# A change to a kernel

A Trainium2 kernel in raw Bass. Each change is traced through the code before it is run; then its result is given, and at the end why.

## The inputs

From the reference program:

~~~python
kernel_name = 'mk_decoder_preln_d1_seqx_r4_38d478'
~~~

The reference program's inputs, by name, type and shape:

~~~text
x: float32 [4, 512, 512]
ctx_1024: float32 [4, 512, 256]
L0_attn_W_DKV_w: float32 [128, 512]
L0_attn_W_DKV_b: float32 [128]
L0_attn_W_UK_w: float32 [2048, 128]
L0_attn_W_UK_b: float32 [2048]
L0_attn_W_UV_w: float32 [2048, 128]
L0_attn_W_UV_b: float32 [2048]
L0_attn_W_KR_w: float32 [64, 128]
L0_attn_W_KR_b: float32 [64]
L0_attn_W_DQ_w: float32 [384, 512]
L0_attn_W_DQ_b: float32 [384]
L0_attn_W_UQ_w: float32 [2048, 384]
L0_attn_W_UQ_b: float32 [2048]
L0_attn_W_QR_w: float32 [64, 128]
L0_attn_W_QR_b: float32 [64]
L0_attn_W_O_w: float32 [512, 2048]
L0_attn_W_O_b: float32 [512]
L0_xattn_Wq: float32 [128, 256]
L0_xattn_bq: float32 [128]
L0_xattn_Wk: float32 [128, 256]
L0_xattn_bk: float32 [128]
L0_ffn_router_w: float32 [8, 512]
L0_ffn_wg: float32 [8, 512, 352]
L0_ffn_wu: float32 [8, 512, 352]
L0_ffn_wd: float32 [8, 352, 512]
L0_ffn_sg: float32 [512, 704]
L0_ffn_su: float32 [512, 704]
L0_ffn_sd: float32 [704, 512]
~~~

## The kernel

This version passes the check below. Parts that the changes do not touch are left out, as marked.

~~~python
from contextlib import ExitStack
import concourse.bass as bass
from concourse import mybir
from concourse.alu_op_type import AluOpType as ALU
ACT = mybir.ActivationFunctionType
AX = mybir.AxisListType
F32 = mybir.dt.float32
F32R = mybir.dt.float32r
U32 = mybir.dt.uint32
I32 = mybir.dt.int32
P = 128
B, S, D = 4, 512, 512
QT = S // P
TT = B * QT
KD = D // P
H, DH = 16, 128
# ... lines 17 to 19 left out
KC = C // P
E, EH, NSH = 8, 352, 2
NE = E + NSH
KH = 3
HW = [128, 128, EH - 256]
EW = KD * 2 * EH + KH * D
LEAST = 2
SLOT_TILES = 2 * TT + E * LEAST
LN_EPS = 1e-5
# ... lines 29 to 32 left out
UNITS = H * B
# ... lines 34 to 37 left out
def decoder_kernel(nc, x, proj_w, proj_b, heads_w, uq_b, uv_b, o_b, ctx_t, qk_w, qk_b,
# ... lines 39 to 43 left out
    with ExitStack() as life:
        def sb(name, shape, dt=F32, stack=life):
            return stack.enter_context(nc.sbuf_tensor(name, shape, dt))
        def sem(name):
            return life.enter_context(nc.semaphore(name))
# ... lines 49 to 69 stand in the diff
        ob_cols = sb("ob_cols", [P, KD], F32, latents)
        ob_wide = pack[:, 0:KD * P]
        ob_row = pack[:, KD * P:KD * P + D]
        early = ExitStack()
        projw_raw = sb("projw_raw", [P, KD, D], F32, early)
# ... lines 75 to 79 left out
        mid = ExitStack()
        qT = sb("qT", [P, 2, 2, S], F32R, mid)
        probs = sb("probs", [P, QT, S], F32, mid)
        pT = sb("pT", [P, 2, 2, QT, S], F32R, mid)
        mixT = sb("mixT", [P, 2, 2, 2, S], F32R, mid)
# ... lines 85 to 90 stand in the diff
        qkw = sb("qkw", [P, 2, KC, 2 * P], F32R, late)
        qkb = sb("qkb", [P, 2], F32, late)
        qk3 = sb("qk3", [P, 2, 2, S], F32R, late)
        probs3 = sb("probs3", [P, QT, S], F32, late)
        pT3 = sb("pT3", [P, 2, 2, QT, S], F32R, late)
        xnT3 = sb("xnT3", [P, 2, 2, KD, S], F32R, late)
# ... lines 97 to 109 stand in the diff
        hidT = sb("hidT", [P, 2, KH, P], F32R, last)
        y_out = sb("y_out", [P, D], F32, last)
        picked = sb("picked", [P, 2, 2, D], F32, last)
        tri = sb("tri", [P, P], F32, last)
        ones4 = sb("ones4", [P, P], F32, last)
        grid_i = sb("grid_i", [P, 2, TT, E], I32, last)
        (logit, gate, pick, pick0, pick1, expert_no, tile_floor, rank, sum_a,
         sum_b) = (sb(f"grid{i}", [P, TT, E], F32, last) for i in range(10))
        top = sb("top", [P, TT, 8], F32, last)
        topi = sb("topi", [P, TT, 8], U32, last)
        topf = sb("topf", [P, TT, 8], F32, last)
        col16 = sb("col16", [P, TT], F32, last)
        col16b = sb("col16b", [P, TT], F32, last)
# ... lines 123 to 132 left out
        bank = [life.enter_context(nc.psum_tensor(f"bank{i}", [P, D], F32)) for i in range(8)]
        def trio(stage):
            return sem(f"{stage}_product"), sem(f"{stage}_high"), sem(f"{stage}_split")
        projw_loaded = sem("projw_loaded")
        bias_loaded = sem("bias_loaded")
        x_loaded = [sem(f"x_loaded{b}") for b in range(B)]
        ident_zero = sem("ident_zero")
        ident_ready = sem("ident_ready")
        var_ready = sem("var_ready")
        rstd_ready = sem("rstd_ready")
        vec_step = sem("vec_step")
# ... lines 144 to 152 left out
        obias_added = sem("obias_added")
# ... lines 154 to 156 left out
        att_product, att_high, att_split = trio("att")
# ... lines 158 to 164 left out
        out_added = sem("out_added")
        mixw_loaded = sem("mixw_loaded")
        ctx_loaded = [sem("ctx_loaded0"), sem("ctx_loaded1")]
# ... lines 168 to 170 left out
        norm3_ready = sem("norm3_ready")
        mix_product, mix_high, mix_split = trio("mix")
        scores3_ready = sem("scores3_ready")
        negmax3_ready = sem("negmax3_ready")
        exp3_done = sem("exp3_done")
        rowinv3_ready = sem("rowinv3_ready")
        probs3_ready = sem("probs3_ready")
        mixed_ready = sem("mixed_ready")
        mixed_added = sem("mixed_added")
        rout_loaded = sem("rout_loaded")
# ... lines 181 to 187 stand in the diff
        grids_ready = sem("grids_ready")
        picks_ready = sem("picks_ready")
        ranks_ready = sem("ranks_ready")
        slots_ready = sem("slots_ready")
        zero_ready = sem("zero_ready")
        zeroed = sem("zeroed")
        scattered = sem("scattered")
        ew_loaded = sem("ew_loaded")
        ew_high = sem("ew_high")
# ... lines 197 to 211 left out
        def mm3(pe, acc, lhs, rhs, first, final):
            pe.matmul(acc, lhs[1], rhs[0], start=first, stop=False)
            pe.matmul(acc, lhs[0], rhs[1], start=False, stop=False)
            return pe.matmul(acc, lhs[0], rhs[0], start=False, stop=final)
        def both(t, *index):
            return t[(slice(None), 0) + index], t[(slice(None), 1) + index]
        def f32(ap):
            return ap.bitcast(F32)
        ALL = slice(None)
        splits, count = {}, 0
# ... lines 222 to 242 left out
        def projections(rows_turned, latent, turned_latent, fold_first):
            for t in range(QT):
                rows_turned(0, t)
            for b in range(B):
# ... lines 247 to 251 left out
                        rows_turned(b + 1, m - 2)
                turned_latent(b)
                if b + 1 < B:
                    for t in range(2, QT):
                        rows_turned(b + 1, t)
# ... lines 257 to 262 stand in the diff
            with eng.Fori(0, UNITS // LAP - 2) as lap:
                for u in range(LAP, 2 * LAP):
                    iteration(u, lap)
            for u in range(UNITS - LAP, UNITS + 3):
                iteration(u, 0)
        def hold(eng, s, value):
            if not isinstance(value, int) or value > 0:
                eng.wait_ge(s, value)
# ... lines 271 to 294 left out
        def _(sp):
            def load_x(b):
                sp.dma_start(resid[:, QT * b:QT * (b + 1), :], xv[:, QT * b:QT * (b + 1), :]).then_inc(x_loaded[b], 16)
            def load_head(h):
                sp.dma_start(pack[:], heads_w[h]).then_inc(pack_loaded, 16)
            load_x(0)
            for dst, src in ((projb, proj_b), (uqb, uq_b), (uvb, uv_b), (ob_cols, o_b)):
                sp.dma_start(dst[:], src).then_inc(bias_loaded, 16)
# ... lines 303 to 305 left out
            sp.wait_ge(fold_product, 2)
            load_head(1)
            sp.wait_ge(fold_product, 4)
            load_head(2)
            sp.wait_ge(zero_ready, 1)
            def lap(pair, another=True):
                sp.wait_ge(att_product, splits["F", 4, 0] + PER_LAP * (pair - 1))
                load_head(2 * pair + 1)
                with sp.Fori((pair - 1) * FILL, (pair - 1) * FILL + FILL) as i:
                    sp.dma_start(sorted_dram[bass.ds(i * P, P), :], zero_rows[:]).then_inc(zeroed, 16)
                if another:
                    sp.wait_ge(att_product, splits["F", 6, 0] + PER_LAP * (pair - 1))
                    load_head(2 * pair + 2)
# ... lines 319 to 334 stand in the diff
            def sorted_rows(n):
                return sorted_dram[bass.ds((n - TT) * P, P), :]
            sp.wait_ge(norm4_ready, TT)
            load_rows(0, xn4[:, 0, :])
            with sp.Fori(1, TT) as n:
                load_rows(n, xn4[:, bass.ds(n, 1), :].rearrange("p o d -> p (o d)"))
            sp.wait_ge(slots_ready, 1)
            sp.wait_ge(scattered, 16 * 2 * TT)
# ... lines 343 to 346 left out
            load_rows(stop, xn4[:, 0, :])
            with sp.Fori(1, TT) as t:
                load_rows(stop + t, xn4[:, bass.ds(t, 1), :].rearrange("p o d -> p (o d)"))
            sp.wait_ge(stored, 16 * TT)
# ... lines 351 to 360 stand in the diff
            pool.wait_ge(ident_zero, 1)
            pool.affine_select(out=ident[:], in_=ident[:], compare_op=ALU.not_equal, fill=1.0, base=0,
                               pattern=[[-1, P]], channel_multiplier=1).then_inc(ident_ready, 1)
            for b in range(B):
                inverse_std()
            def iteration(u, lap):
                for s in range(QT):
                    if has(u + 1):
# ... lines 369 to 371 left out
                        pool.tensor_scalar(probs[:, s, :], probs[:, s, :], rowinv[:, n % 8:n % 8 + 1], None,
                                           ALU.mult).then_inc(probs_ready, 1)
                    if outs_of(u, s) and outs_of(u, s)[0] >= (LAPS - 1) * B and u >= UNITS - LAP:
# ... lines 375 to 377 left out
                        pool.wait_ge(out_added, QT * bb + i + 1)
                        pool.tensor_tensor(resid[:, t, :], resid[:, t, :], ob_row, ALU.add).then_inc(obias_added, 1)
            laps(pool, iteration)
            def ctx_low(b):
# ... lines 382 to 398 stand in the diff
                for k in range(KH):
                    o = KD * 2 * EH + k * D
                    pool.dma_start(ew_raw[0:HW[k], o:o + D], down_w[pos, k * P:k * P + HW[k], :]).then_inc(ew_loaded, 16)
            def expert_low(pos):
                pool.wait_ge(ew_high, 2 * pos + 2)
                for rws, c0, c1 in ((P, 0, EW - D), (HW[2], EW - D, EW)):
# ... lines 405 to 420 stand in the diff
            pool.wait_ge(zeroed, 16 * FILL * (LAPS - 1))
            pool.wait_ge(norm4_ready, TT)
            for t in range(TT):
                for c in range(2):
                    pool.indirect_dma_start(sorted_dram, bass.IndirectOffsetOnAxis(ap=choice_row[:, c, t:t + 1], axis=0),
                                            xn4[:, t, :], None).then_inc(scattered, 16)
# ... lines 427 to 433 left out
            def store_out(t):
                pool.wait_ge(combined, t + 1)
                pool.dma_start(ov[:, t, :], resid[:, t, :]).then_inc(stored, 16)
# ... lines 437 to 446 left out
        def _(act):
            def copy(dst, src, scale=1.0):
                return act.activation(dst, src, ACT.Copy, scale=scale)
# ... lines 450 to 455 left out
            copy(projw[:, 0, :, :], projw_raw[:]).then_inc(projw_high, 1)
            def rows_high(b, t):
                act.wait_ge(proj_product, proj_no["rows", b, t])
                copy(xnT1[:, b % 2, 0, :, t * P:(t + 1) * P],
                     bank[t % 2][:].rearrange("p (k c) -> p k c", k=KD)).then_inc(proj_high, 1)
            def latent_high(b, m):
                cols = slice(b * S, (b + 1) * S)
                act.wait_ge(proj_product, proj_no["latent", b, m])
                dst = ckvT[:, 0, cols] if m == 0 else cqT[:, 0, m - 1, cols]
                act.activation(dst, bank[2 + m][:], ACT.Identity, bias=projb[:, m:m + 1]).then_inc(proj_high, 1)
            def turned_part(b):
                act.wait_ge(turned, 2 * b + 1)
                copy(ckv[:, b, 0, :, :], bank[6][:].rearrange("p (k c) -> p k c", k=QT)).then_inc(turned_high, 1)
            def fold_first(j):
                for i, kind in enumerate("MN"):
                    act.wait_ge(fold_product, 2 * j + i + 1)
                    fold_high_part(kind, j, 0, bank[6 + i]).then_inc(fold_high, 1)
            act.wait_ge(bias_loaded, 16 * 4)
            projections(rows_high, latent_high, turned_part, fold_first)
            def iteration(u, lap):
                tiles = lap * (QT * LAP)
                for s in range(QT):
                    if has(u):
                        act.wait_ge(att_product, split_no("T", u, s, lap))
# ... lines 480 to 486 left out
                    if s == 2 and has(u + 2):
                        q = u + 2
                        act.wait_ge(att_product, split_no("Q", q, 0, lap))
                        act.activation(qT[:, q % 2, 0, :], bank[4][:], ACT.Identity,
                                       bias=qb_now[:, q % 2:q % 2 + 1]).then_inc(att_high, 1)
                    if s == 3 and fold_of(u):
                        kind, j = fold_of(u)
                        act.wait_ge(att_product, split_no("F", u, 0, lap))
                        fold_high_part(kind, j, (u // LAP + lap + 1) % 2, bank[4]).then_inc(att_high, 1)
                    if s == 3 and has(u - 1):
                        v = u - 1
                        act.wait_ge(att_product, split_no("V", v, 0, lap))
# ... lines 499 to 547 stand in the diff
            def silu(n):
                act.wait_ge(gu_ready, n + 1)
                act.activation(silu_g[:], bank[0][:, 0:EH], ACT.Silu).then_inc(silu_done, 1)
            def hid_part(n):
                act.wait_ge(hidT_product, n + 1)
                for k, rws in ((slice(0, 2), P), (slice(2, 3), HW[2])):
                    copy(hidT[0:rws, 0, k, :],
                         bank[2][0:rws, k.start * P:k.stop * P].rearrange("p (k c) -> p k c", c=P)).then_inc(hidT_high, 1)
            def take_routed(n):
                act.wait_ge(y_ready, n + 1)
                act.wait_ge(routed_stored, (n - TT + 1) * 16)
                copy(y_out[:], bank[3][:]).then_inc(y_taken, 1)
# ... lines 560 to 566 left out
            def unit(n, slot, last_slot, stage, tile, last_stage, last_tile, opens=None, more=True):
# ... lines 568 to 573 left out
                if opens is not None and not (isinstance(opens, int) and opens == NE - 1):
                    if last_stage != "routed":
                        act.wait_ge(y_ready, n)
                    expert_high(opens + 1)
# ... lines 578 to 584 stand in the diff
            step, norms = [0], [0]
            def own(op):
# ... lines 587 to 606 stand in the diff
                return dve.scalar_tensor_tensor(dst, src, bias, f32(hi), ALU.add, ALU.subtract)
            def fold_low_part(kind, h, j, slot, src):
                if kind == "M":
                    dve.tensor_scalar(qb_now[:, j:j + 1], src[:, QC:QC + 1], SCALE, None, ALU.mult)
                    dve.tensor_tensor(ob_cols[:], ob_cols[:], src[:, QC + 1:QC + 1 + KD], ALU.add)
# ... lines 612 to 620 left out
            def latent_low(b, m):
                cols = slice(b * S, (b + 1) * S)
                dve.wait_ge(proj_high, proj_no["latent", b, m])
                hi, lo = (ckvT[:, i, cols] if m == 0 else cqT[:, i, m - 1, cols] for i in range(2))
                low_bias(lo, bank[2 + m][:], projb[:, m:m + 1], hi).then_inc(proj_split, 1)
# ... lines 626 to 628 left out
            def fold_first(j):
                for i, kind in enumerate("MN"):
                    dve.wait_ge(fold_high, 2 * j + i + 1)
                    fold_low_part(kind, j, j, 0, bank[6 + i]).then_inc(fold_split, 1)
# ... lines 633 to 636 left out
            low(projw[:, 1, :, :], projw_raw[:], projw[:, 0, :, :]).then_inc(projw_split, 1)
            projections(rows_low, latent_low, turned_part, fold_first)
            def invert(n, lap):
                dve.wait_ge(exp_done, n + 1 + lap * (QT * LAP))
                dve.reciprocal(rowinv[:, n % 8:n % 8 + 1], rowsum[:, n % 8:n % 8 + 1]).then_inc(rowinv_ready, 1)
            def iteration(u, lap):
                tiles = lap * (QT * LAP)
                q, v = u + 2, u - 1
                for s in range(QT):
# ... lines 646 to 648 left out
                    if has(u + 1):
                        dve.wait_ge(scores_ready, n + 1 + tiles)
                        dve.tensor_reduce(negmax[:, n % 8:n % 8 + 1], bank[s % 2][:], AX.X, ALU.max,
                                          negate=True).then_inc(negmax_ready, 1)
# ... lines 653 to 656 left out
                    if s == 2 and has(q):
                        dve.wait_ge(att_high, split_no("Q", q, 0, lap))
                        low_bias(qT[:, q % 2, 1, :], bank[4][:], qb_now[:, q % 2:q % 2 + 1], qT[:, q % 2, 0, :]).then_inc(att_split, 1)
                    if s == 3 and fold_of(u):
                        kind, j = fold_of(u)
                        dve.wait_ge(att_high, split_no("F", u, 0, lap))
                        fold_low_part(kind, None, j, (u // LAP + lap + 1) % 2, bank[4]).then_inc(att_split, 1)
# ... lines 664 to 671 left out
                    if outs_of(u, s):
                        bb, i = outs_of(u, s)
                        m = QT * bb + i
                        t = QT * (bb % B) + i
                        dve.wait_ge(out_ready, m + 1 + lap * (QT * LAP // 2))
                        dve.tensor_tensor(resid[:, t, :], resid[:, t, :], bank[6 + m % 2][:], ALU.add).then_inc(out_added, 1)
                    if s == 3 and has(v):
# ... lines 679 to 729 stand in the diff
                return row.unsqueeze(1).to_broadcast([P, TT, E])
            def then(op):
                dve.wait_ge(vec_step, own(op))
            dve.wait_ge(grids_ready, 2)
# ... lines 734 to 740 stand in the diff
            then(dve.tensor_reduce(col16[:], gate[:], AX.X, ALU.add))
            then(dve.reciprocal(col16b[:], col16[:]))
            then(dve.tensor_tensor(gate[:], gate[:], wide(col16b[:]), ALU.mult))
            for t in range(TT):
                n = own(dve.max(top[:, t, :], gate[:, t, :]))
            dve.wait_ge(vec_step, n)
            for t in range(TT):
                n = own(dve.max_index(topi[:, t, :], top[:, t, :], gate[:, t, :]))
            dve.wait_ge(vec_step, n)
# ... lines 750 to 752 left out
            dve.tensor_tensor(pick[:], pick0[:], pick1[:], ALU.add).then_inc(picks_ready, 1)
# ... lines 754 to 777 left out
            ends, _ = running(ends_a, ends_b, None, E)
# ... lines 779 to 792 left out
            def x_low(n):
                dve.wait_ge(x_high, n + 1)
                low(xT[:, 1], bank[4][:].rearrange("p (k c) -> p k c", k=KD), xT[:, 0]).then_inc(x_split, 1)
            def hidden(n):
                dve.wait_ge(silu_done, n + 1)
                dve.tensor_tensor(hid[:], silu_g[:], bank[1][:, 0:EH], ALU.mult).then_inc(hid_ready, 1)
# ... lines 799 to 832 left out
        def _(pe):
# ... lines 834 to 862 left out
            def turn(b):
                pe.wait_ge(proj_split, proj_no["latent", b, 0])
                if b < 2:
                    pe.wait_ge(fold_split, 2 * b + 2)
                if b:
                    pe.wait_ge(turned_high, b)
                    pe.wait_ge(turned_low, b)
                for part in range(2):
                    for t in range(QT):
                        c = b * S + t * P
                        op = pe.transpose(bank[6 + part][:, t * P:(t + 1) * P], f32(ckvT[:, part, c:c + P]), ident[:])
                    op.then_inc(turned, 1)
# ... lines 875 to 888 left out
            def iteration(u, lap):
# ... lines 890 to 892 left out
                if has(u + 1):
                    pe.wait_ge(att_split, split_no("Q", u + 1, 0, lap))
                for s in range(QT):
                    if has(u + 1):
                        n = QT * (u + 1) + s
                        hold(pe, exp_done, n - 1 + tiles)
                        mm3(pe, bank[s % 2][:], both(qT[:, (u + 1) % 2], slice(s * P, (s + 1) * P)),
                            both(ckvT, slice(b_s * S, (b_s + 1) * S)), True, True).then_inc(scores_ready, 1)
                    if has(u):
# ... lines 902 to 907 left out
                        op.then_inc(att_product, 1)
                    if has(q) and s in (0, 2):
                        if s == 0:
# ... lines 911 to 914 left out
                            elif q:
                                pe.wait_ge(att_split, split_no("Q", q - 1, 0, lap))
# ... lines 917 to 919 left out
                        if s == 2:
                            op.then_inc(att_product, 1)
                    if s == 3 and fold_of(u):
                        kind, j = fold_of(u)
                        h = 2 * (u // LAP + lap + 1) + j
                        pe.wait_ge(att_split, split_no("Q", q, 0, lap))
                        pe.wait_ge(pack_loaded, 16 * h + 16)
                        fold(kind, h, bank[4]).then_inc(att_product, 1)
                    if s == 3 and u == UNITS - LAP:
                        pe.wait_ge(att_split, split_no("Q", q, 0, lap))
# ... lines 930 to 934 left out
                    if has(v):
# ... lines 936 to 940 left out
                        if s == QT - 1:
                            op.then_inc(att_product, 1)
                    if outs_of(u, s):
# ... lines 944 to 946 left out
                        hold(pe, out_added, m - 1 + lap * (QT * LAP // 2))
                        slot = (bb // B + lap) % 2
                        for j in range(2):
                            op = mm3(pe, bank[6 + m % 2][:], both(mixT[:, bb % 2, j], slice(i * P, (i + 1) * P)),
# ... lines 951 to 1034 stand in the diff
                hold(pe, x_split, n)
                for k in range(KD):
                    op = pe.transpose(bank[4][:, k * P:(k + 1) * P], rows[:, k * P:(k + 1) * P], ident[:])
                op.then_inc(x_product, 1)
            def gate_up(n, slot):
# ... lines 1040 to 1052 left out
            def down(n, slot):
                pe.wait_ge(hidT_split, 2 * n + 2)
                hold(pe, y_taken, n)
                for k in range(KH):
                    o = KD * 2 * EH + k * D
                    rws = HW[k]
# ... lines 1059 to 1109 left out
        "router_w": tiles(f["router_w"].T),
# ... lines 1111 to 1120 left out
~~~

## The check

Each version is built for the chip and then run in the instruction-level simulator with its race detector on. The run must end, and the outputs must be finite and agree with the reference within bounds. A version can fail by a data race, a semaphore race, a deadlock, NaN or inf, wrong values, a read of memory that it has not written, or a refusal by the build. The simulator fills memory that was never written with NaN and refuses most reads of bytes that still belong to an earlier tile.

## Change 1, to the kernel above

~~~diff
--- before.py
+++ after.py
@@ -49,21 +49,23 @@
         resid = sb("resid", [P, TT, D])
         ident = sb("ident", [P, P])
         zero_rows = sb("zero_rows", [P, D])
-        stats = sb("stats", [P, QT, 6])
-        moments = sb("moments", [P, QT, 2])
-        rstd = sb("rstd", [P, QT])
-        vareps = sb("vareps", [P, QT])
+        stats = sb("stats", [P, 2, QT, 6])
+        moments = sb("moments", [P, 2, QT, 2])
+        rstd = sb("rstd", [P, 2, QT])
+        vareps = sb("vareps", [P, 2, QT])
         neg_half = sb("neg_half", [P, QT])
+        routw_raw = sb("routw_raw", [P, KD, E])
+        routw = sb("routw", [P, 2, KD, E], F32R)
         negmax = sb("negmax", [P, 8])
         rowsum = sb("rowsum", [P, 8])
         rowinv = sb("rowinv", [P, 8])
         latents = ExitStack()
         ckvT = sb("ckvT", [P, 2, B * S], F32R, latents)
         ckv = sb("ckv", [P, B, 2, QT, KVC], F32R, latents)
+        n_sb = sb("n_sb", [P, 2, 2, 2, D], F32R, latents)
         cqT = sb("cqT", [P, 2, KQ, B * S], F32R, latents)
         pack = sb("pack", [P, PACK], F32, latents)
         m_sb = sb("m_sb", [P, 2, 2, QC], F32R, latents)
-        n_sb = sb("n_sb", [P, 2, 2, 2, D], F32R, latents)
         qb_now = sb("qb_now", [P, 2], F32, latents)
         uqb = sb("uqb", [P, H], F32, latents)
         uvb = sb("uvb", [P, H], F32, latents)
@@ -85,6 +87,8 @@
         mid.close()
         latents.close()
         late = ExitStack()
+        xn4 = sb("xn4", [P, TT, D], F32, late)
+        xT4 = sb("xT4", [P, 2, 2, KD, P], F32R, late)
         ctx_raw = sb("ctx_raw", [P, 2, KC, S], F32, late)
         ctxT = sb("ctxT", [P, 2, KC, S], F32R, late)
         qkw_raw = sb("qkw_raw", [P, KC, 2 * P], F32, late)
@@ -97,13 +101,11 @@
         xn3 = sb("xn3", [P, QT, D], F32, late)
         late.close()
         last = ExitStack()
-        xn4 = sb("xn4", [P, TT, D], F32, last)
-        xT4 = sb("xT4", [P, 2, 2, KD, P], F32R, last)
+        last.enter_context(nc.sbuf_tensor("xn4_kept", [P, TT, D], F32))
+        last.enter_context(nc.sbuf_tensor("xT4_kept", [P, 2, 2, KD, P], F32R))
         xT = xT4[:, 0]
         ew_raw = sb("ew_raw", [P, EW], F32, last)
         ew = sb("ew", [P, 2, 2, EW], F32R, last)
-        routw_raw = sb("routw_raw", [P, KD, E], F32, last)
-        routw = sb("routw", [P, 2, KD, E], F32R, last)
         rows = sb("rows", [P, D], F32, last)
         silu_g = sb("silu_g", [P, EH], F32, last)
         hid = sb("hid", [P, EH], F32, last)
@@ -181,7 +183,6 @@
         rout_high = sem("rout_high")
         rout_split = sem("rout_split")
         norm4_ready = sem("norm4_ready")
-        ln4_product, ln4_high, ln4_split = trio("ln4")
         logits_ready = sem("logits_ready")
         gate_shift = sem("gate_shift")
         gate_exp = sem("gate_exp")
@@ -257,6 +258,93 @@
         proj_no = {}
         projections(lambda b, t: proj_no.update({("rows", b, t): len(proj_no) + 1}),
                     lambda b, m: proj_no.update({("latent", b, m): len(proj_no) + 1}), lambda b: None, lambda j: None)
+        def mixing(context, project, score, invert, turn, stats3, var3, center3, rows3, mix, add, var4, center4, rows4):
+            context(0)
+            project(0)
+            context(1)
+            for s in range(QT):
+                score(0, s)
+                stats3(0, s)
+                invert(0, s)
+            var3(0)
+            turn(0, 0)
+            turn(0, 1)
+            for s in range(QT):
+                center3(0, s)
+                if s < 2:
+                    turn(0, 2 + s)
+            for s in range(QT):
+                rows3(0, s)
+            for b in range(B):
+                ahead, behind = b + 1 < B, b > 0
+                if ahead:
+                    project(b + 1)
+                    if b + 2 < B:
+                        context(b + 2)
+                mix(b, 0)
+                if ahead:
+                    score(b + 1, 0)
+                    stats3(b + 1, 0)
+                    stats3(b + 1, 1)
+                    invert(b + 1, 0)
+                    score(b + 1, 1)
+                if behind:
+                    center4(b - 1, 0)
+                    center4(b - 1, 1)
+                    rows4(b - 1, 0)
+                if ahead:
+                    invert(b + 1, 1)
+                add(b, 0)
+                mix(b, 1)
+                if behind:
+                    rows4(b - 1, 1)
+                if ahead:
+                    score(b + 1, 2)
+                    stats3(b + 1, 2)
+                    stats3(b + 1, 3)
+                    var3(b + 1)
+                    invert(b + 1, 2)
+                    score(b + 1, 3)
+                if behind:
+                    center4(b - 1, 2)
+                    center4(b - 1, 3)
+                    rows4(b - 1, 2)
+                if ahead:
+                    invert(b + 1, 3)
+                add(b, 1)
+                mix(b, 2)
+                if behind:
+                    rows4(b - 1, 3)
+                if ahead:
+                    turn(b + 1, 0)
+                    center3(b + 1, 0)
+                    center3(b + 1, 1)
+                    turn(b + 1, 1)
+                    rows3(b + 1, 0)
+                    rows3(b + 1, 1)
+                add(b, 2)
+                mix(b, 3)
+                if ahead:
+                    turn(b + 1, 2)
+                    center3(b + 1, 2)
+                    center3(b + 1, 3)
+                    turn(b + 1, 3)
+                    rows3(b + 1, 2)
+                    rows3(b + 1, 3)
+                add(b, 3)
+                var4(b)
+            for s in range(QT):
+                center4(B - 1, s)
+                rows4(B - 1, s)
+        def none(*_):
+            pass
+        mix_no = {}
+        def count_mix(kind):
+            return lambda *step: mix_no.update({(kind,) + step: len(mix_no) + 1})
+        mixing(none, lambda b: [count_mix("project")(b, i) for i in range(2)], none, none, count_mix("turn"), none, none,
+               none, count_mix("rows3"), none, none, none, none, count_mix("rows4"))
+        def split_bank(n):
+            return bank[2 + n % 3]
         def laps(eng, iteration):
             for u in range(-2, LAP):
                 iteration(u, 0)
@@ -319,16 +407,14 @@
             with sp.Fori(1, LAPS - 1) as pair:
                 lap(pair)
             lap(LAPS - 1, another=False)
-            sp.wait_ge(obias_added, TT)
-            sp.wait_ge(out_added, QT * UNITS // 2)
+            sp.wait_ge(att_product, splits["Q", UNITS - 1, 0])
             sp.dma_start(qkw_raw[:], qk_w).then_inc(mixw_loaded, 16)
             sp.dma_start(qkb[:], qk_b).then_inc(mixw_loaded, 16)
+            sp.dma_start(routw_raw[:], router_w).then_inc(rout_loaded, 16)
             for b in range(B):
                 if b >= 2:
                     sp.wait_ge(ctx_split, b - 1)
                 sp.dma_start(ctx_raw[:, b % 2, :, :], ctx_t[:, :, b * S:(b + 1) * S]).then_inc(ctx_loaded[b % 2], 16)
-            sp.wait_ge(mixed_added, TT)
-            sp.dma_start(routw_raw[:], router_w).then_inc(rout_loaded, 16)
             def load_rows(n, src):
                 hold(sp, x_product, n)
                 sp.dma_start(rows[:], src).then_inc(rows_loaded, 16)
@@ -351,10 +437,10 @@
         @block.gpsimd
         def _(pool):
             norms = [0]
-            def inverse_std():
+            def inverse_std(which=0):
                 norms[0] += 1
                 pool.wait_ge(var_ready, norms[0])
-                pool.tensor_tensor(rstd[:], vareps[:], neg_half[:], ALU.pow).then_inc(rstd_ready, 1)
+                pool.tensor_tensor(rstd[:, which], vareps[:, which], neg_half[:], ALU.pow).then_inc(rstd_ready, 1)
             pool.memset(zero_rows[:], 0.0).then_inc(zero_ready, 1)
             pool.memset(neg_half[:], -0.5)
             pool.memset(ident[:], 0.0).then_inc(ident_zero, 1)
@@ -382,17 +468,16 @@
                 pool.wait_ge(ctx_high, b + 1)
                 pool.tensor_tensor(ctxT[:, 1, :, :], ctx_raw[:, b % 2, :, :], f32(ctxT[:, 0, :, :]),
                                    ALU.subtract).then_inc(ctx_split, 1)
-            def probs_tile(n):
+            def probs_tile(b, s):
+                n = QT * b + s
                 pool.wait_ge(rowinv3_ready, n + 1)
-                pool.tensor_scalar(probs3[:, n % QT, :], probs3[:, n % QT, :], rowinv[:, n % 8:n % 8 + 1], None,
+                pool.tensor_scalar(probs3[:, s, :], probs3[:, s, :], rowinv[:, n % 8:n % 8 + 1], None,
                                    ALU.mult).then_inc(probs3_ready, 1)
-            ctx_low(0)
-            for b in range(B):
-                inverse_std()
-                for s in range(QT):
-                    probs_tile(QT * b + s)
-                if b + 1 < B:
-                    ctx_low(b + 1)
+            def var4_pool(b):
+                inverse_std(1)
+                if b == B - 2:
+                    pool.wait_ge(mixed_added, TT - QT)
+                    load_expert(0)
             def load_expert(pos):
                 hold(pool, ew_split, pos)
                 pool.dma_start(ew_raw[:, 0:KD * 2 * EH], gate_up_w[pos]).then_inc(ew_loaded, 16)
@@ -405,16 +490,15 @@
                     op = pool.tensor_tensor(ew[0:rws, pos % 2, 1, c0:c1], ew_raw[0:rws, c0:c1],
                                             f32(ew[0:rws, pos % 2, 0, c0:c1]), ALU.subtract)
                 op.then_inc(ew_split, 1)
+            mixing(ctx_low, none, none, probs_tile, none, none, lambda b: inverse_std(0), none, none, none, none, var4_pool,
+                   none, none)
             pool.wait_ge(mixed_added, TT)
-            load_expert(0)
             pool.iota(grid_i[:, 0], pattern=[[0, TT], [1, E]], base=0, channel_multiplier=0)
             pool.iota(grid_i[:, 1], pattern=[[P, TT], [0, E]], base=0, channel_multiplier=0)
             pool.memset(ones4[:], 1.0).then_inc(grids_ready, 1)
             pool.wait_ge(grids_ready, 1)
             pool.affine_select(out=tri[:], in_=ones4[:], compare_op=ALU.is_gt, fill=0.0, base=0,
                                pattern=[[1, P]], channel_multiplier=-1).then_inc(grids_ready, 1)
-            for b in range(B):
-                inverse_std()
             expert_low(0)
             load_expert(1)
             pool.wait_ge(slots_ready, 1)
@@ -499,49 +583,47 @@
                         copy(mixT[:, v // 2 % 2, v % 2, 0, :], bank[5][:]).then_inc(att_high, 1)
             act.wait_ge(proj_split, B * (QT + 1 + KQ))
             laps(act, iteration)
-            act.wait_ge(obias_added, TT)
+            def expert_high(pos):
+                act.wait_ge(ew_loaded, 64 * pos + 64)
+                for rws, c0, c1 in ((P, 0, EW - D), (HW[2], EW - D, EW)):
+                    copy(ew[0:rws, pos % 2, 0, c0:c1], ew_raw[0:rws, c0:c1]).then_inc(ew_high, 1)
             act.wait_ge(mixw_loaded, 32)
             copy(qkw[:, 0, :, :], qkw_raw[:]).then_inc(mixw_high, 1)
-            prod = [0]
-            def high(dst, src, bias=None):
-                prod[0] += 1
-                act.wait_ge(mix_product, prod[0])
+            act.wait_ge(rout_loaded, 16)
+            copy(routw[:, 0, :, :], routw_raw[:]).then_inc(rout_high, 1)
+            def high(dst, n, bias=None, k=KD):
+                act.wait_ge(mix_product, n)
+                src = split_bank(n)[:]
                 if bias is None:
-                    copy(dst, src).then_inc(mix_high, 1)
+                    copy(dst, src.rearrange("p (k c) -> p k c", k=k)).then_inc(mix_high, 1)
                 else:
                     act.activation(dst, src, ACT.Identity, bias=bias).then_inc(mix_high, 1)
             def ctx_part(b):
                 act.wait_ge(ctx_loaded[b % 2], 16 * (b // 2 + 1))
+                if b:
+                    act.wait_ge(mix_product, mix_no["project", b - 1, 1])
                 copy(ctxT[:, 0, :, :], ctx_raw[:, b % 2, :, :]).then_inc(ctx_high, 1)
+            def project_part(b):
                 for i in range(2):
-                    high(qk3[:, i, 0, :], bank[4 + i][:], qkb[:, i:i + 1])
+                    high(qk3[:, i, 0, :], mix_no["project", b, i], qkb[:, i:i + 1])
             def exp_tile(b, s):
                 n = QT * b + s
                 act.wait_ge(negmax3_ready, n + 1)
                 act.activation(probs3[:, s, :], bank[s % 2][:], ACT.Exp, bias=negmax[:, n % 8:n % 8 + 1],
                                accum_out=rowsum[:, n % 8:n % 8 + 1]).then_inc(exp3_done, 1)
-            def norm_part(b, s):
-                high(xnT3[:, b % 2, 0, :, s * P:(s + 1) * P], bank[4 + s % 2][:].rearrange("p (k c) -> p k c", k=KD))
             def turn_part(b, s):
-                high(pT3[:, b % 2, 0, :, s * P:(s + 1) * P], bank[2 + s % 2][:].rearrange("p (k c) -> p k c", k=QT))
-            for b in range(B):
-                ctx_part(b)
-                for s in range(QT):
-                    exp_tile(b, s)
-                    norm_part(b, s)
-                for s in range(QT):
-                    turn_part(b, s)
-            act.wait_ge(rout_loaded, 16)
-            copy(routw[:, 0, :, :], routw_raw[:]).then_inc(rout_high, 1)
-            for t in range(TT):
-                act.wait_ge(ln4_product, t + 1)
-                copy(xT4[:, t % 2, 0], bank[t % 2][:].rearrange("p (k c) -> p k c", k=KD)).then_inc(ln4_high, 1)
+                high(pT3[:, b % 2, 0, :, s * P:(s + 1) * P], mix_no["turn", b, s], k=QT)
+            def rows3_part(b, s):
+                high(xnT3[:, b % 2, 0, :, s * P:(s + 1) * P], mix_no["rows3", b, s])
+            def rows4_part(b, s):
+                high(xT4[:, s % 2, 0], mix_no["rows4", b, s])
+            def mix_part(b, s):
+                if (b, s) == (B - 1, 2):
+                    expert_high(0)
+            mixing(ctx_part, project_part, exp_tile, none, turn_part, none, none, none, rows3_part, mix_part, none, none,
+                   none, rows4_part)
             act.wait_ge(gate_shift, 1)
             act.activation(gate[:], gate[:], ACT.Exp).then_inc(gate_exp, 1)
-            def expert_high(pos):
-                act.wait_ge(ew_loaded, 64 * pos + 64)
-                for rws, c0, c1 in ((P, 0, EW - D), (HW[2], EW - D, EW)):
-                    copy(ew[0:rws, pos % 2, 0, c0:c1], ew_raw[0:rws, c0:c1]).then_inc(ew_high, 1)
             def x_part(n):
                 act.wait_ge(x_product, n + 1)
                 copy(xT[:, 0], bank[4][:].rearrange("p (k c) -> p k c", k=KD)).then_inc(x_high, 1)
@@ -578,7 +660,6 @@
             def end(n):
                 hid_part(n - 1)
             act.sem_inc(routed_stored, 16)
-            expert_high(0)
             units(act, begin, unit, end)
         @block.vector
         def _(dve):
@@ -587,20 +668,27 @@
                 step[0] += 1
                 op.then_inc(vec_step, 1)
                 return step[0]
+            def row_stats(b, s, which=0):
+                return dve.bn_stats(stats[:, which, s, :], resid[:, QT * b + s, :])
+            def variance(which=0):
+                for s in range(QT):
+                    n = own(dve.bn_aggr(moments[:, which, s, :], stats[:, which, s, :]))
+                dve.wait_ge(vec_step, n)
+                dve.tensor_scalar(vareps[:, which], moments[:, which, :, 1], LN_EPS, None, ALU.add).then_inc(var_ready, 1)
+                norms[0] += 1
+                return norms[0]
+            def center(xn, b, s, norm, which=0):
+                dve.wait_ge(rstd_ready, norm)
+                return dve.tensor_scalar(xn, resid[:, QT * b + s, :], moments[:, which, s, 0:1], rstd[:, which, s:s + 1],
+                                         ALU.subtract, ALU.mult)
             def normalize(xn, b, ready, tiles_free, tiles_free_value):
-                for t in range(QT):
-                    n = own(dve.bn_stats(stats[:, t, :], resid[:, QT * b + t, :]))
+                for s in range(QT):
+                    n = own(row_stats(b, s))
                 dve.wait_ge(vec_step, n)
-                for t in range(QT):
-                    n = own(dve.bn_aggr(moments[:, t, :], stats[:, t, :]))
-                dve.wait_ge(vec_step, n)
-                dve.tensor_scalar(vareps[:], moments[:, :, 1], LN_EPS, None, ALU.add).then_inc(var_ready, 1)
-                norms[0] += 1
-                dve.wait_ge(rstd_ready, norms[0])
+                norm = variance()
                 hold(dve, tiles_free, tiles_free_value)
-                for t in range(QT):
-                    dve.tensor_scalar(xn[:, t, :], resid[:, QT * b + t, :], moments[:, t, 0:1], rstd[:, t:t + 1],
-                                      ALU.subtract, ALU.mult).then_inc(ready, 1)
+                for s in range(QT):
+                    center(xn[:, s, :], b, s, norm).then_inc(ready, 1)
             def low(dst, src, hi, scale=1.0):
                 return dve.scalar_tensor_tensor(dst, src, scale, f32(hi), ALU.mult, ALU.subtract)
             def low_bias(dst, src, bias, hi):
@@ -679,51 +767,62 @@
                         dve.wait_ge(att_high, split_no("V", v, 0, lap))
                         low(mixT[:, v // 2 % 2, v % 2, 1, :], bank[5][:], mixT[:, v // 2 % 2, v % 2, 0, :]).then_inc(att_split, 1)
             laps(dve, iteration)
-            dve.wait_ge(obias_added, TT)
             dve.wait_ge(mixw_high, 1)
             low(qkw[:, 1, :, :], qkw_raw[:], qkw[:, 0, :, :]).then_inc(mixw_high, 1)
-            prod = [0]
-            def split(dst, src, hi, bias=None):
-                prod[0] += 1
-                dve.wait_ge(mix_high, prod[0])
-                (low(dst, src, hi) if bias is None else low_bias(dst, src, bias, hi)).then_inc(mix_split, 1)
-            def invert3(n):
+            dve.wait_ge(rout_high, 1)
+            low(routw[:, 1, :, :], routw_raw[:], routw[:, 0, :, :]).then_inc(rout_split, 1)
+            stats_step, norm_of = {}, {}
+            def split(dst, hi, n, bias=None, k=KD):
+                dve.wait_ge(mix_high, n)
+                src = split_bank(n)[:]
+                if bias is None:
+                    low(dst, src.rearrange("p (k c) -> p k c", k=k), hi).then_inc(mix_split, 1)
+                else:
+                    low_bias(dst, src, bias, hi).then_inc(mix_split, 1)
+            def project_low(b):
+                for i in range(2):
+                    split(qk3[:, i, 1, :], qk3[:, i, 0, :], mix_no["project", b, i], qkb[:, i:i + 1])
+            def score_max(b, s):
+                n = QT * b + s
+                dve.wait_ge(scores3_ready, n + 1)
+                dve.tensor_reduce(negmax[:, n % 8:n % 8 + 1], bank[s % 2][:], AX.X, ALU.max,
+                                  negate=True).then_inc(negmax3_ready, 1)
+            def invert3(b, s):
+                n = QT * b + s
                 dve.wait_ge(exp3_done, n + 1)
                 dve.reciprocal(rowinv[:, n % 8:n % 8 + 1], rowsum[:, n % 8:n % 8 + 1]).then_inc(rowinv3_ready, 1)
-            for b in range(B + 1):
-                if b < B:
-                    for i in range(2):
-                        split(qk3[:, i, 1, :], bank[4 + i][:], qk3[:, i, 0, :], qkb[:, i:i + 1])
-                    normalize(xn3, b, norm3_ready, mix_product, (2 + QT + QT) * (b - 1) + 2 + QT)
-                for s in range(QT):
-                    n = QT * b + s
-                    if b < B:
-                        dve.wait_ge(scores3_ready, n + 1)
-                        dve.tensor_reduce(negmax[:, n % 8:n % 8 + 1], bank[s % 2][:], AX.X, ALU.max,
-                                          negate=True).then_inc(negmax3_ready, 1)
-                        part = (slice(None), slice(s * P, (s + 1) * P))
-                        split(xnT3[(ALL, b % 2, 1) + part], bank[4 + s % 2][:].rearrange("p (k c) -> p k c", k=KD),
-                              xnT3[(ALL, b % 2, 0) + part])
-                        invert3(n)
-                    if b:
-                        t = QT * (b - 1) + s
-                        dve.wait_ge(mixed_ready, t + 1)
-                        dve.tensor_tensor(resid[:, t, :], resid[:, t, :], bank[6 + t % 2][:], ALU.add).then_inc(mixed_added, 1)
-                if b < B:
-                    for s in range(QT):
-                        part = (slice(None), slice(s * P, (s + 1) * P))
-                        split(pT3[(ALL, b % 2, 1) + part], bank[2 + s % 2][:].rearrange("p (k c) -> p k c", k=QT),
-                              pT3[(ALL, b % 2, 0) + part])
-            dve.wait_ge(mixed_added, TT)
-            for b in range(B):
-                normalize(xn4[:, QT * b:QT * (b + 1)], b, norm4_ready, ln4_product, 0)
-                if b == 0:
-                    dve.wait_ge(rout_high, 1)
-                    low(routw[:, 1, :, :], routw_raw[:], routw[:, 0, :, :]).then_inc(rout_split, 1)
-                for t in range(QT * b, QT * (b + 1)):
-                    dve.wait_ge(ln4_high, t + 1)
-                    low(xT4[:, t % 2, 1], bank[t % 2][:].rearrange("p (k c) -> p k c", k=KD),
-                        xT4[:, t % 2, 0]).then_inc(ln4_split, 1)
+            def part_low(t, b, s, n, k=KD):
+                part = (slice(None), slice(s * P, (s + 1) * P))
+                split(t[(ALL, b % 2, 1) + part], t[(ALL, b % 2, 0) + part], n, k=k)
+            def turn_low(b, s):
+                part_low(pT3, b, s, mix_no["turn", b, s], QT)
+            def rows3_low(b, s):
+                part_low(xnT3, b, s, mix_no["rows3", b, s])
+            def stats3(b, s):
+                dve.wait_ge(obias_added, QT * b + s + 1)
+                stats_step["3", b] = own(row_stats(b, s))
+            def var3(b):
+                dve.wait_ge(vec_step, stats_step["3", b])
+                norm_of["3", b] = variance()
+            def center3(b, s):
+                if b:
+                    dve.wait_ge(mix_product, mix_no["rows3", b - 1, s])
+                center(xn3[:, s, :], b, s, norm_of["3", b]).then_inc(norm3_ready, 1)
+            def add(b, s):
+                t = QT * b + s
+                dve.wait_ge(mixed_ready, t + 1)
+                dve.tensor_tensor(resid[:, t, :], resid[:, t, :], bank[6 + t % 2][:], ALU.add).then_inc(mixed_added, 1)
+                dve.wait_ge(mixed_added, t + 1)
+                stats_step["4", b] = own(row_stats(b, s, 1))
+            def var4(b):
+                dve.wait_ge(vec_step, stats_step["4", b])
+                norm_of["4", b] = variance(1)
+            def center4(b, s):
+                center(xn4[:, QT * b + s, :], b, s, norm_of["4", b], 1).then_inc(norm4_ready, 1)
+            def rows4_low(b, s):
+                split(xT4[:, s % 2, 1], xT4[:, s % 2, 0], mix_no["rows4", b, s])
+            mixing(none, project_low, score_max, invert3, turn_low, stats3, var3, center3, rows3_low, none, add, var4,
+                   center4, rows4_low)
             def wide(col):
                 return col.unsqueeze(2).to_broadcast([P, TT, E])
             def across(row):
@@ -734,7 +833,7 @@
             then(dve.tensor_copy(expert_no[:], grid_i[:, 0]))
             then(dve.tensor_copy(tile_floor[:], grid_i[:, 1]))
             dve.wait_ge(logits_ready, TT)
-            then(dve.tensor_copy(logit[:], bank[2][:, 0:TT * E].rearrange("p (t e) -> p t e", e=E)))
+            then(dve.tensor_copy(logit[:], bank[5][:, 0:TT * E].rearrange("p (t e) -> p t e", e=E)))
             then(dve.tensor_reduce(col16[:], logit[:], AX.X, ALU.max))
             dve.tensor_tensor(gate[:], logit[:], wide(col16[:]), ALU.subtract).then_inc(gate_shift, 1)
             dve.wait_ge(gate_exp, 1)
@@ -951,84 +1050,63 @@
                                      (n_sb[:, slot, 0, j, :], n_sb[:, slot, 1, j, :]), j == 0, j == 1)
                         op.then_inc(out_ready, 1)
             laps(pe, iteration)
-            pe.wait_ge(obias_added, TT)
             pe.wait_ge(mixw_high, 2)
-            made = [0]
-            def product(op):
-                made[0] += 1
-                op.then_inc(mix_product, 1)
-            ends = {}
+            def begin_split(n):
+                hold(pe, mix_split, n - 3)
+                return split_bank(n)
             def project3(b):
                 pe.wait_ge(ctx_split, b + 1)
-                if b:
-                    pe.wait_ge(mix_split, ends["norm", b - 1, QT - 1])
                 for i in range(2):
+                    acc = begin_split(mix_no["project", b, i])
                     for k in range(KC):
-                        op = mm3(pe, bank[4 + i][:], both(qkw, k, slice(i * P, (i + 1) * P)), both(ctxT, k, ALL),
+                        op = mm3(pe, acc[:], both(qkw, k, slice(i * P, (i + 1) * P)), both(ctxT, k, ALL),
                                  k == 0, k == KC - 1)
-                    product(op)
-                ends["project", b] = made[0]
+                    op.then_inc(mix_product, 1)
             def scores3(b, s):
                 n = QT * b + s
                 if s == 0:
-                    pe.wait_ge(mix_split, ends["project", b])
+                    pe.wait_ge(mix_split, mix_no["project", b, 1])
                 hold(pe, exp3_done, n - 1)
                 mm3(pe, bank[s % 2][:], both(qk3[:, 0], slice(s * P, (s + 1) * P)), both(qk3[:, 1], ALL), True, True).then_inc(scores3_ready, 1)
-            def norm3(b, s):
+            def rows3(b, s):
                 pe.wait_ge(norm3_ready, QT * b + s + 1)
-                if s >= 2:
-                    pe.wait_ge(mix_split, ends["norm", b, s - 2])
+                acc = begin_split(mix_no["rows3", b, s])
                 for k in range(KD):
-                    op = pe.transpose(bank[4 + s % 2][:, k * P:(k + 1) * P], xn3[:, s, k * P:(k + 1) * P], ident[:])
-                product(op)
-                ends["norm", b, s] = made[0]
+                    op = pe.transpose(acc[:, k * P:(k + 1) * P], xn3[:, s, k * P:(k + 1) * P], ident[:])
+                op.then_inc(mix_product, 1)
             def turn3(b, s):
                 pe.wait_ge(probs3_ready, QT * b + s + 1)
-                if s >= 2:
-                    pe.wait_ge(mix_split, ends["turn", b, s - 2])
+                acc = begin_split(mix_no["turn", b, s])
                 for k in range(QT):
-                    op = pe.transpose(bank[2 + s % 2][:, k * P:(k + 1) * P], probs3[:, s, k * P:(k + 1) * P], ident[:])
-                product(op)
-                ends["turn", b, s] = made[0]
+                    op = pe.transpose(acc[:, k * P:(k + 1) * P], probs3[:, s, k * P:(k + 1) * P], ident[:])
+                op.then_inc(mix_product, 1)
             def mix3(b, s):
                 t = QT * b + s
                 if s == 0:
-                    pe.wait_ge(mix_split, ends["turn", b, QT - 1])
+                    pe.wait_ge(mix_split, max(mix_no["turn", b, QT - 1], mix_no["rows3", b, QT - 1]))
                 hold(pe, mixed_added, t - 1)
                 for k in range(QT):
                     op = mm3(pe, bank[6 + t % 2][:], both(xnT3[:, b % 2], k, slice(s * P, (s + 1) * P)),
                              both(pT3[:, b % 2], k, ALL), k == 0, k == QT - 1)
                 op.then_inc(mixed_ready, 1)
-            for b in range(B + 1):
-                if b < B:
-                    project3(b)
-                for s in range(QT):
-                    if b < B:
-                        scores3(b, s)
-                        norm3(b, s)
-                    if b:
-                        mix3(b - 1, s)
-                if b < B:
-                    for s in range(QT):
-                        turn3(b, s)
-            def logits(t):
-                pe.wait_ge(ln4_split, t + 1)
+            def logits(b, s):
+                t = QT * b + s
+                pe.wait_ge(mix_split, mix_no["rows4", b, s])
                 for k in range(KD):
-                    op = mm3(pe, bank[2][:, t * E:(t + 1) * E], both(xT4[:, t % 2], k, ALL), both(routw, k, ALL),
+                    op = mm3(pe, bank[5][:, t * E:(t + 1) * E], both(xT4[:, t % 2], k, ALL), both(routw, k, ALL),
                              k == 0, k == KD - 1)
                 op.then_inc(logits_ready, 1)
-            pe.wait_ge(mixed_added, TT)
-            for t in range(TT):
+            def rows4(b, s):
+                t = QT * b + s
                 pe.wait_ge(norm4_ready, t + 1)
-                hold(pe, ln4_split, t - 1)
+                acc = begin_split(mix_no["rows4", b, s])
                 for k in range(KD):
-                    op = pe.transpose(bank[t % 2][:, k * P:(k + 1) * P], xn4[:, t, k * P:(k + 1) * P], ident[:])
-                op.then_inc(ln4_product, 1)
-                if t == 0:
-                    pe.wait_ge(rout_split, 1)
+                    op = pe.transpose(acc[:, k * P:(k + 1) * P], xn4[:, t, k * P:(k + 1) * P], ident[:])
+                op.then_inc(mix_product, 1)
                 if t:
-                    logits(t - 1)
-            logits(TT - 1)
+                    logits((t - 1) // QT, (t - 1) % QT)
+            mixing(none, project3, scores3, none, turn3, none, none, none, rows3, mix3, none, none, none, rows4)
+            logits(B - 1, QT - 1)
             pe.wait_ge(gate_shift, 1)
             def turn_rows(n):
                 pe.wait_ge(rows_loaded, 16 * n + 16)
~~~

### Trace

1. The hunks, in order.
 - Persistent SBUF: `stats`, `moments`, `rstd`, `vareps` gain an axis of 2. `routw_raw` and `routw` move here.
 - `latents`: `n_sb` moves from behind `m_sb` to directly behind `ckv`.
 - `late`: `xn4` and `xT4` become its first two tensors. `last` reserves the same shapes as `xn4_kept` and `xT4_kept`.
 - Semaphores: the `ln4` trio goes.
 - `mixing`, `mix_no`, `split_bank` (banks 2, 3, 4) are added as a common schedule.
 - SP: the waits on `obias_added` and `out_added` before the mixing loads become one wait on `att_product`. The router load moves up.
 - Pool: `inverse_std(which)`, `var4_pool`, an earlier `load_expert(0)`.
 - ACT: `expert_high` earlier, `high` by product number.
 - DVE: per-tile statistics, centering, adds. Logits are read from bank 5.
 - PE: the entry wait on `obias_added` goes, `begin_split` is added, and the `rout_split` wait goes.

2. Split banks. mix_no counts project(0) as 1, 2 and turn(0,0..3) as 3..6, so the banks are 3, 4, then 2, 3, 4, 2. `hold(pe, mix_split, n - 3)` makes product 4 (bank 3) wait for split 1, which was also bank 3. A middle case is product 7, rows3(0,0), in bank 3, which waits for split 4, bank 3. ACT waits `mix_product` n and DVE waits `mix_high` n on the same bank. The reuse distance matches.

3. Order of the numbered products. PE, ACT, DVE and Pool call the same `mixing`, and PE's four producers are project, turn, rows3 and rows4, exactly the four counted. For rows4 in batch b, `rows4(b - 1, s)` is reached in the same place on PE, ACT and DVE. The numbering agrees.

4. Does the removed `rout_split` wait leave `routw` unordered with `logits`? DVE issues `low(routw[:, 1...` before every `split`, and `logits` waits for `mix_split` at a rows4 number, long after it. PE also waits `mixw_high` 2. The `mix_split` increment waited for sits on a Vector operation issued after that write, so this is not where trouble lies.

5. Statistics with two sets. `add` waits `mixed_added` t+1 before `row_stats(b, s, 1)`, and `var4` waits for the last own step. Set 0 serves batch b+1 while set 1 serves b. Pool runs var3(b+1) before var4(b), as does DVE, so the single `var_ready` count has one order: var3(0), var3(1), var4(0), and so on. This closes on the common schedule.

6. SBUF addresses, counted from the start of `latents`, in bytes per partition. `turned_part` splits a 512-column bank with k=QT=4, so KVC is 128.
 - `ckvT` is 2*2048*4 = 16384, at 0 to 16384.
 - `ckv` is 4*2*4*128*4 = 16384, at 16384 to 32768.
 - `n_sb` is 2*2*2*512*4 = 16384, at 32768 to 49152. Slot 0 is 32768 to 40960 and slot 1 is 40960 to 49152.
 - `late` starts at the same base after `mid.close()` and `latents.close()`.
 - `xn4` is 16*512*4 = 32768, at 0 to 32768.
 - `xT4` is 2*2*4*128*4 = 8192, at 32768 to 40960.
 - `ctx_raw` therefore starts at 40960, the first byte of `n_sb` slot 1. Its half for b=0 holds KC*512*4 bytes, at least 2048 whatever KC is.

7. Is slot 1 of `n_sb` dead when SP loads `ctx_raw[:, 0]`? UNITS is 64. An out tile is indexed `t = QT * (bb % B) + i`, one lap makes `QT * LAP // 2` of them, and a lap takes two heads (`load_head(2 * pair + 1)`, `load_head(2 * pair + 2)`). So LAP is 8 and LAPS is 8. The test `outs_of(u, s)[0] >= (LAPS - 1) * B` shows bb is absolute in the tail, from 28 to 31 for the last pair. With lap=0, `slot = (bb // B + lap) % 2` gives 7 % 2 = 1. The last pair's output products read `n_sb[:, 1, 0, j, :]` and `n_sb[:, 1, 1, j, :]`, exactly the bytes from 40960 on.

8. When are those reads? In `iteration`, Q for q = u+2 is produced at s == 2, so Q of unit 63 is at u = 61. The mixed value of v = u-1 = 63 is produced at u = 64, and only after it can the outs for bb = 31 (units 62 and 63) run. The tail goes to u = UNITS + 2 = 66. So PE reads slot 1 for several iterations after Q of unit 63.

9. What orders SP against them? The printed lines are `sp.wait_ge(att_product, splits["Q", UNITS - 1, 0])`, then the DMAs of `qkw_raw`, `qkb` and `routw_raw`, then, for b=0 with no wait, `sp.dma_start(ctx_raw[:, b % 2, :, :], ...)`. That count is met at u = 61. Nothing there mentions `out_ready` or `out_added`. The removed pair `obias_added` TT and `out_added` QT*UNITS//2 had covered all output products. The wait for `att_product` covers Q's readers of `cqT` only, and `ctx_raw` does not lie on `cqT`. SP's queue is independent of PE's, so the DMA write and the PE reads of slot 1 are unordered.

10. Could an earlier wait of SP imply it? `lap(LAPS - 1, another=False)` waits on `att_product` for the fold of the last pair and then loads `pack`, all before Q of unit 63. It proves nothing about later out products. The load for b=1 has no extra wait either, since `ctx_split` is asked for only from b >= 2.

11. The remaining places. The tensors after `ctx_raw` depend on C and KQ, whose lines are left out. `xn3` and `pT3` are first written behind `scores3_ready` or `mix_product`, which PE raises after its attention laps; the Trainium skill's TensorE page says matmuls start and complete in program order, so those writes follow the out products. `xn4` lands on `ckvT` and `ckv`, and center4 runs after `mixed_ready`, also after the laps. `load_expert(0)` waits `mixed_added` 12, after project(3) has read `ctxT`. Logits in bank 5 come well after the last V is taken.

12. Weighing. The deciding fault is the load of `ctx_raw[:, 0]` into `n_sb` slot 1 while PE still has outs of the last head pair to make. It depends on no unseen size, only on the base at 40960. It occurs before any mixing product, so a race detector would meet it first; damaged weights giving wrong values would be the consequence. The forecast is a data race.

Verdict before the run: it fails with a data race (chance of passing: 7 in 100).

### Result

The version failed with a data race.

~~~text
RaceCondition: Single-core race (core 0)
WRITE(ctx_raw) without proper synchronization with prior op READ(n_sb) which is PE instruction #4197, but this WRITE is only synchronized with PE instructions through #4181. The current op is SDMA packets on HWDGE queue of SP (qSPDynamicHW) engines 0,1,2,3,4,5,6,7,8,9,10,11,12,13,14,15 (#76 on engine 0).
Prior Instruction I-6819 :  PE Matmult out=[dt.float32@bank7_set:[[512, 128], [1, 512]]] in=[dt.float32r@n_sb_set+2048:[[4096, 128], [1, 512]], dt.float32r@mixT_set+2176:[[4096, 128], [1, 128]]] start_tensor_calc=False stop_tensor_calc=False tile_size=(128, 128) tile_position=(0, 0) 
Current Instruction I-137 :  SP DMACopy out=[dt.float32@ctx_raw_set:[[2048, 128], [512, 2], [1, 512]]] in=[dt.float32@ctx_t_set:[[2048, 256], [1, 1], [1, 512]]] queue=qSPDynamicHW mode=Copy oob_is_err=True cce_op=AluOpType.bypass single_packet=False ant_dge_precooked=False  update:S[ctx_loaded0]+=16
~~~

## Trying a fix

Steps 6 to 9 found this: `n_sb_set+2048` in I-6819 is slot 1's first element, and I-137 is the first `ctx_raw` load, covered only to PE #4181 while #4197 reads. Only the context loads touch `n_sb`, so only they need `out_added`.

~~~diff
--- before.py
+++ after.py
@@ -412,4 +412,5 @@
             sp.dma_start(qkb[:], qk_b).then_inc(mixw_loaded, 16)
             sp.dma_start(routw_raw[:], router_w).then_inc(rout_loaded, 16)
+            sp.wait_ge(out_added, QT * UNITS // 2)
             for b in range(B):
                 if b >= 2:
~~~

All 128 values of `out_added` follow their output products, so no read of `n_sb` remains when either half of `ctx_raw` is written. The weight and router loads keep their early place. The attention laps need nothing from these later SP loads, so no cycle appears. The remaining risk is a second fault in the new `mixing` schedule or in an overlap with left-out sizes; the printed orders appear closed, so a pass is likely. Chance of passing: 84 in 100.

The patched version passed the check.

The run confirms that the `out_added` wait before the context loads removes the race; the patched version was not run on a chip. It cures the fault. It gives up those loads' overlap with the last outs and also waits for DVE's adds; `out_ready` at the same count would cover the same reads (not run). "Only the context loads touch `n_sb`" holds of SP's early loads: `xT4` and the later `ew_raw` also lie on its old bytes.

## Why change 1 failed

Before the change, one wait on `out_added` stood ahead of every mixing load, so any buffer reused by such a load was free of the last output products. The change replaced it by a wait chosen for another buffer's readers.

Rule, from the code and message: a DMA that writes reused bytes must be ordered after every earlier access of them, and after another engine's accesses by a wait of its issuing engine or by earlier waits that imply it. The Trainium skill's page "Trainium Architecture — The Big Picture" calls unsynced concurrent access to the same memory a real hazard, so on a chip the products could read overwritten weights too (not run).

The trace in hindsight. The trace's forecast was right. Steps 6 to 9 decided it, and they hold but for one wording: step 9 says that the `att_product` wait covers Q's readers of `cqT` only, while the message counts every PE instruction through #4181 as covered. That outs run up to the end of the tail is likely, since `outs_of` is left out.

The message settles KC as 2, which step 6 only bounded. It also confirms the slot, which step 7 derived although `outs_of` is left out. Step 8 took bb = 31 as its example. The named read has `mixT` offset 2176 = 2048 + 128, so bb is odd and i = 1, likely an earlier bb than 31.

Step 11 left the tensors after `ctx_raw` open. With KC = 2, `qkw_raw` stands at 57344, inside `cqT`, so its load is covered by the Q wait. The patched version leaves it there and passes, so no second fault showed.

To carry over. When tensors are repacked over a dead region and a DMA's entry wait is loosened in the same change, compute the byte range each early load hits and check that its waits put it after every earlier access of those bytes.
